# A change to a kernel

A Trainium2 kernel in raw Bass. Each change is traced through the code before it is run; then its result is given, and at the end why.

## The inputs

From the reference program:

~~~python
kernel_name = 'mk_xattn_ffn_d1_seqx_r4_30f332'
~~~

The reference program's inputs, by name, type and shape:

~~~text
x: float32 [8, 100, 256]
ctx_1024: float32 [8, 361, 256]
L0_xattn_Wq: float32 [256, 256]
L0_xattn_bq: float32 [256]
L0_xattn_Wk: float32 [256, 256]
L0_xattn_bk: float32 [256]
L0_xattn_Wv: float32 [256, 256]
L0_xattn_bv: float32 [256]
L0_xattn_Wo: float32 [256, 256]
L0_xattn_bo: float32 [256]
L0_ffn_router_w: float32 [256, 8]
L0_ffn_expert_bias: float32 [8]
L0_ffn_w1: float32 [8, 256, 256]
L0_ffn_w2: float32 [8, 256, 256]
L0_ffn_w3: float32 [8, 256, 256]
L0_ffn_sw1: float32 [256, 256]
L0_ffn_sw2: float32 [256, 256]
L0_ffn_sw3: float32 [256, 256]
~~~

## The kernel

This version passes the check below. Parts that the changes do not touch are left out, as marked.

~~~python
from contextlib import ExitStack
from typing import Any, NamedTuple
import numpy as np
import concourse.bass as bass
from concourse import mybir
F32 = mybir.dt.float32
F32R = mybir.dt.float32r
BF16 = mybir.dt.bfloat16
I32 = mybir.dt.int32
U32 = mybir.dt.uint32
ACT = mybir.ActivationFunctionType
ALU = mybir.AluOpType
AX_X = mybir.AxisListType.X
P = 128
BANK = 512
EPS = 1e-5
PARTS = 3
RUNS = [(0, 3), (1, 3), (2, 1)]
PASSES = [(0, 0), (1, 0), (0, 1)]
class Step(NamedTuple):
    pair: Any
    odd: int
    @property
    def n(self):
        return 2 * self.pair + self.odd
    def plus(self, k):
        return Step(self.pair + (self.odd + k) // 2, (self.odd + k) % 2)
def at(n):
    return Step(n // 2, n % 2)
def row(ap, n):
    return ap[bass.ds(n, 1)].rearrange("a r c -> (a r) c")
def wait_count(eng, sem, count):
    if isinstance(count, int) and count <= 0:
        return
    eng.wait_ge(sem, count)
def xattn_ffn(nc, x, ctx_in, wq, bq, wk, bk, wv, bv, wo, bo, router_w, expert_bias,
              w1, w2, w3, sw1, sw2, sw3, out):
    B, SQ, D = x.shape
    SK = ctx_in.shape[1]
    H = 16
    HD = D // H
    E, _, F = w1.shape
    KC = D // P
    FC = F // P
    TC = (SK + P - 1) // P
    SKP = TC * P
    LAST = SK - (TC - 1) * P
    SKE = SK + SK % 2
    HG = 4
    G = H // HG
    GQ = HG * SQ
    STACK = sum(k for _, k in RUNS) * HD
    ROWS = STACK + PARTS
    ONES = STACK // 32 * 32
    NT = B * SQ
    HALF = NT // 2
    HB = B // 2
    HM = H // KC
    SCALE = HD ** -0.5
    NW = 3
    S_BANKS = TC
    with ExitStack() as ctx:
        def sb(name, shape, dt=F32):
            return ctx.enter_context(nc.sbuf_tensor(name, shape, dt))
        def sem(name):
            return ctx.enter_context(nc.semaphore(name))
        ident = sb("ident", [P, P])
        identb = sb("identb", [P, P], BF16)
        half_neg = sb("half_neg", [P, B])
# ... lines 70 to 72 left out
        wkv_sb = sb("wkv_sb", [P, 2, KC, D])
        f32r_a = sb("f32r_a", [P, 2 * (2 * KC * D + KC * SKP)], F32R)
        def cut_a(offset, *dims):
            size = 1
            for n in dims:
                size *= n
            v = f32r_a[:, offset:offset + size]
            names = "abc"[:len(dims)]
            return v.rearrange(f"p ({' '.join(names)}) -> p {' '.join(names)}", **dict(zip(names, dims)))
# ... lines 82 to 98 left out
        qr = sb("qr", [P, KC, NT])
        qp = sb("qp", [P, PARTS, KC, NT], BF16)
        qst_all = sb("qst_all", [STACK, H, NT], BF16)
        cx = [sb(f"cx{i}", [P, TC, D]) for i in range(2)]
        ct_part = [cut_a(4 * KC * D + i * KC * SKP, KC, SKP) for i in range(2)]
        kf = sb("kf", [P, KC, SK])
        kr = sb("kr", [P, KC, SK])
        kp = sb("kp", [P, KC, PARTS, SK], BF16)
        kst = [sb(f"kst{i}", [ROWS, H, SKP], BF16) for i in range(2)]
        qst = [sb(f"qst{i}", [ROWS, H, SQ], BF16) for i in range(2)]
        vaug = [sb(f"vaug{i}", [P, TC, H, 2 * HD]) for i in range(2)]
        negm = sb("negm", [SQ, H])
        negm_r = sb("negm_r", [SQ, H])
        mp = [sb(f"mp{i}", [SQ, PARTS, HM], BF16) for i in range(2)]
        mts = [sb(f"mts{i}", [PARTS * HM, SQ], BF16) for i in range(2)]
        probs = [sb(f"probs{i}", [P, TC, GQ]) for i in range(2)]
        den = sb("den", [P, G * SQ])
        ctxn = sb("ctxn", [P, G * SQ])
# ... lines 117 to 123 left out
        biased = sb("biased", [SQ, B, E])
        top8 = sb("top8", [SQ, B, 8])
        top8_i = sb("top8_i", [SQ, B, 8], U32)
        top8_f = sb("top8_f", [SQ, B, 8])
        is_first = sb("is_first", [SQ, B, E])
        is_second = sb("is_second", [SQ, B, E])
        chosen = sb("chosen", [SQ, B, E])
        gate = sb("gate", [SQ, B, 1 + E])
        w_raw = [t[:, :, :].rearrange("p c t -> p (c t)")[:, 0:NW * KC * F].rearrange(
            "p (w c n) -> p w c n", w=NW, c=KC) for t in (xnT, qr)]
        w_part = [[sb(f"w_part{i}_{j}", [P, NW, KC, F], F32R) for j in range(2)] for i in range(2)]
        sil, hm = (qf[:, :, :].rearrange("p c t -> p (c t)")[:, i * FC * HALF:(i + 1) * FC * HALF].rearrange(
            "p (m t) -> p m t", m=FC) for i in range(2))
        h_part = [[cut_a((2 * i + j) * FC * HALF, FC, HALF) for j in range(2)] for i in range(2)]
        q_dram = nc.dram_tensor("q_parts", [PARTS, D, NT], BF16, kind="Internal").ap()
        k_dram = [nc.dram_tensor(f"k_parts{i}", [KC, HM, HD, PARTS, SK], BF16, kind="Internal").ap() for i in range(2)]
        bank = [ctx.enter_context(nc.psum_tensor(f"bank{i}", [P, BANK], F32)) for i in range(8)]
        s_bank = bank[0:3]
        o_bank = bank[3]
        m_bank = bank[4:6]
        mt_bank = [bank[3][0:PARTS * HM, G * SQ:G * SQ + SQ // 2].bitcast(BF16),
                   bank[4][0:PARTS * HM, 0:SQ // 2].bitcast(BF16)]
        g_bank = bank[6:8]
        up_bank = [bank[0:2], bank[2:4]]
        y_bank = [bank[4:6], bank[6:8]]
        s_ones = sem("ident_base")
        s_ident = sem("ident_ready")
        s_const = sem("consts_ready")
        s_kones = sem("k_stack_ones")
        s_step = sem("shift_chain")
        s_nrm = sem("norm_chain")
        s_apart = sem("wait_apart")
        s_iota = sem("iota_ready")
        d_x = sem("x_in")
        d_wkv = [sem("wk_in"), sem("wv_in")]
        d_wq = sem("wq_in")
        d_bias = sem("bias_in")
        d_late = sem("late_consts_in")
        s_wkv_hi = sem("wkv_hi_ready")
        s_wkv_lo = sem("wkv_lo_ready")
        s_vec = sem("vector_chain")
        s_gp = sem("pool_chain")
        s_var = sem("var_ready")
# ... lines 167 to 170 left out
        s_q_mm = sem("q_projected")
        s_qf = sem("qf_ready")
        s_qp = sem("q_parts_ready")
        d_q = [sem(f"q_parts_stored{i}") for i in range(2)]
        d_qst = [sem(f"q_stack_in{i}") for i in range(2)]
        d_cx = [sem(f"ctx_in{i}") for i in range(2)]
        s_ct_mm = sem("ctx_transposed")
        s_ct_hi = sem("ctxT_hi_ready")
        s_ct_lo = sem("ctxT_lo_ready")
        s_k_mm = sem("k_projected")
        s_k_ev = sem("k_evacuated")
        s_v_mm = sem("v_projected")
        s_v_ev = sem("v_evacuated")
        s_kp = sem("k_parts_ready")
        d_k = [sem(f"k_parts_stored_m{m}") for m in range(KC)]
# ... lines 186 to 189 left out
        s_m_mm = sem("max_scores_done")
        s_m_rd = sem("max_reduced")
        s_mp = sem("shift_parts_ready")
        s_mt_mm = sem("shift_transposed")
        s_mt_ev = sem("shift_evacuated")
        d_shift = [[sem(f"shift{i}_in_m{m}") for m in range(KC)] for i in range(2)]
        s_s_mm = sem("scores_done")
# ... lines 197 to 199 left out
        s_o_mm = sem("attn_out_done")
        s_o_ev = sem("attn_out_added")
        s_xn2 = sem("xn2_ready")
        s_x2_mm = sem("xn2_transposed")
# ... lines 204 to 223 left out
        PV0 = 2
        O0 = 2
        ACC0 = B
        block = ctx.enter_context(nc.Block())
        def half_batches(half):
            return range(half * HB, half * HB + HB)
        @block.sync
        def _(sp):
            def load_ctx(b):
                wait_count(sp, s_ct_mm, KC * (b.n - 1))
                sp.dma_start(cx[b.odd][:, 0:TC - 1, :], row(ctx_in, b.n)[0:(TC - 1) * P, :].rearrange(
                    "(c p) d -> p c d", p=P)).then_inc(d_cx[b.odd], 16)
                sp.dma_start(cx[b.odd][0:LAST, TC - 1, :], row(ctx_in, b.n)[(TC - 1) * P:SK, :]).then_inc(d_cx[b.odd], 16)
            def stack_k(b):
                for m in range(KC):
                    sp.wait_ge(s_kp, KC * b.n + m + 1)
                    sp.dma_start(k_dram[b.odd][m].rearrange("h d k t -> (h d) k t"), kp[:, m, :, :]).then_inc(d_k[m], 16)
                for m in range(KC):
                    sp.wait_ge(d_k[m], 16 * (b.n + 1))
                    sp.sem_inc(s_apart, 1)
                    if not (isinstance(b.pair, int) and b.n < 2):
                        sp.wait_ge(s_s_mm, TC * (G * (b.n - 2) + G // KC * (m + 1)))
                        sp.sem_inc(s_apart, 1)
                    first = 0
                    for _, parts in RUNS:
                        sp.dma_start(kst[b.odd][first:first + parts * HD, m * HM:(m + 1) * HM, 0:SK],
                                     k_dram[b.odd][m][:, :, 0:parts, :].rearrange("h d k t -> (d k) h t")
                                     ).then_inc(d_kst[b.odd][m], 16)
# ... lines 252 to 265 left out
            def load_expert(s, first, second, third):
                wait_count(sp, s_w_lo, s.n - 1)
                for i, w in enumerate((first, second, third)):
                    sp.dma_start(w_raw[s.odd][:, i, :, :], w.rearrange("(c p) n -> p c n", p=P)).then_inc(d_w[s.odd], 16)
# ... lines 270 to 278 left out
            sp.wait_ge(s_const, 6)
            for j in range(HG):
                rows = slice(32 * j + HD, 32 * j + 2 * HD)
                sp.dma_start(wo_pad[rows, :, :],
                             wo.rearrange("(g j d) n -> j d g n", j=HG, d=HD)[j]).then_inc(d_late, 16)
                sp.dma_start(bv_pad[rows, :], bv.rearrange("(g j d) -> j d g", j=HG, d=HD)[j],
                             allow_slow_non_contiguous=True).then_inc(d_late, 16)
            sp.dma_start(bo_row[:, :], bo.rearrange("(a n) -> a n", a=1)).then_inc(d_late, 16)
# ... lines 287 to 296 left out
            def iteration(i, load=True, stack=True):
                if load:
                    load_ctx(i.plus(3))
                if stack:
                    stack_k(i.plus(2))
# ... lines 302 to 318 left out
        def _(gp):
            gp.memset(ident[:, :], 0.0).then_inc(s_ones, 1)
            gp.memset(identb[:, :], 0.0).then_inc(s_ones, 1)
            gp.wait_ge(s_ones, 2)
            for t in (ident, identb):
                gp.affine_select(out=t[:, :], in_=t[:, :], compare_op=ALU.not_equal, fill=1.0, base=0,
                                 pattern=[[-1, P]], channel_multiplier=1).then_inc(s_ident, 1)
            gp.memset(half_neg[:, :], -0.5).then_inc(s_gp, 1)
            pair_of_ones = float(np.array([0x3F803F80], np.uint32).view(np.float32)[0])
            for i in range(2):
                gp.memset(kst[i][:, :, SK:SKP], 0.0).then_inc(s_kones, 1)
            gp.wait_ge(s_kones, 2)
            for i in range(2):
# ... lines 332 to 335 left out
            for i in range(2):
                v = vaug[i][:, TC - 1, :, :].rearrange("p h d -> p (h d)")
                gp.affine_select(out=v, in_=v, compare_op=ALU.is_ge, fill=0.0, base=LAST - 1,
                                 pattern=[[0, 2 * D]], channel_multiplier=-1).then_inc(s_gp, 1)
# ... lines 340 to 343 left out
            def split_k(b):
                for m in range(KC):
                    n = 2 * (KC * b.n + m) + 3
                    gp.wait_ge(s_k_ev, KC * b.n + m + 1)
                    gp.tensor_tensor(kr[:, m, :], kf[:, m, :], kp[:, m, 0, :], ALU.subtract).then_inc(s_gp, 1)
                    gp.wait_ge(s_gp, n + 1)
                    wait_count(gp, d_k[m], 16 * b.n)
                    gp.sem_inc(s_apart, 1)
                    gp.tensor_copy(kp[:, m, 1, :], kr[:, m, :]).then_inc(s_gp, 1)
                    gp.wait_ge(s_gp, n + 2)
                    gp.tensor_tensor(kp[:, m, 2, :], kr[:, m, :], kp[:, m, 1, :], ALU.subtract).then_inc(s_kp, 1)
# ... lines 355 to 359 left out
            def cut_weights(s):
                gp.wait_ge(s_w_hi, s.n + 1)
                wait_count(gp, s_dn, 2 * (s.n - 1))
                gp.tensor_tensor(w_part[s.odd][1][:, :, :, :], w_raw[s.odd][:, :, :, :],
                                 w_part[s.odd][0][:, :, :, :].bitcast(F32), ALU.subtract).then_inc(s_w_lo, 1)
            def cut_hidden(s, cut_next=True):
                for half in range(2):
                    if half == 1 and cut_next:
                        cut_weights(s.plus(1))
                    u = 2 * s.n + half
                    gp.wait_ge(s_h_hi, u + 1)
                    wait_count(gp, s_dn, u - 1)
                    gp.tensor_tensor(h_part[half][1][:, :, :], hm[:, :, :],
                                     h_part[half][0][:, :, :].bitcast(F32), ALU.subtract).then_inc(s_h_lo, 1)
            cut_weights(at(0))
            for n, batches in enumerate(LN2):
                cols = slice(batches[0], batches[-1] + 1)
                gp.wait_ge(s_var, n + 2)
                gp.tensor_tensor(rstd[:, cols], var_eps[:, cols], half_neg[0:SQ, cols], ALU.pow).then_inc(s_rstd, 1)
            cut_hidden(at(0))
            with gp.Fori(0, E // 2 - 1) as pair:
                for odd in range(2):
                    cut_hidden(Step(pair, odd).plus(1))
            cut_hidden(at(E - 1))
            cut_hidden(at(E), cut_next=False)
        @block.scalar
        def _(act):
            act.sem_inc(s_exp, EXP0)
            q_bank = [bank[4:6], bank[0:2]]
            def ctx_hi(b):
                wait_count(act, s_v_mm, 2 * b.n)
                for c in range(KC):
                    act.wait_ge(s_ct_mm, KC * b.n + c + 1)
                    act.activation(ct_part[0][:, c, :], g_bank[c][:, 0:SKP], ACT.Copy).then_inc(s_ct_hi, 1)
            def query(half):
                cols = slice(half * HALF, (half + 1) * HALF)
                for c in range(KC):
                    act.wait_ge(s_xt_mm, KC * half + c + 1)
                    act.activation(xnT[:, c, cols], bank[2 * half + c][:, 0:HALF], ACT.Copy).then_inc(s_xt, 1)
                for m in range(KC):
                    act.wait_ge(s_q_mm, KC * half + m + 1)
                    act.activation(qf[:, m, cols], q_bank[half][m][:, 0:HALF], ACT.Identity, bias=bq_col[:, m:m + 1])
                    act.activation(qp[:, 0, m, cols], q_bank[half][m][:, 0:HALF], ACT.Identity,
                                   bias=bq_col[:, m:m + 1]).then_inc(s_qf, 1)
            def evacuate_k(b, m):
                wait_count(act, s_kp, KC * (b.n - 1) + m + 1)
                wait_count(act, d_k[m], 16 * b.n)
                act.wait_ge(s_k_mm, KC * b.n + m + 1)
                act.activation(kf[:, m, :], g_bank[m][:, 0:SK], ACT.Identity, bias=bk_col[:, m:m + 1])
                act.activation(kp[:, m, 0, :], g_bank[m][:, 0:SK], ACT.Identity,
                               bias=bk_col[:, m:m + 1]).then_inc(s_k_ev, 1)
            def evacuate_v(b):
                wait_count(act, s_pv, G * (b.n - 1) + PV0)
                act.wait_ge(s_v_mm, 2 * b.n + 1)
                act.activation(vaug[b.odd][:, 0:TC - 1, :, HD:2 * HD],
                               g_bank[0][:, 0:(TC - 1) * D].rearrange("p (c h d) -> p c h d", h=H, d=HD),
                               ACT.Copy).then_inc(s_v_ev, 1)
                act.wait_ge(s_v_mm, 2 * b.n + 2)
                act.activation(vaug[b.odd][0:LAST, TC - 1, :, HD:2 * HD],
                               g_bank[1][0:LAST, 0:D].rearrange("p (h d) -> p h d", d=HD),
                               ACT.Copy).then_inc(s_v_ev, 1)
            def stack_q(b):
                wait_count(act, s_s_mm, G * TC * (b.n - 1))
                act.activation(qst[b.odd][0:STACK, :, :],
                               qst_all[:, :, bass.ds(b.n * SQ, SQ)], ACT.Copy).then_inc(s_qst, 1)
            def stack_shift(b, m):
                act.wait_ge(s_mt_mm, KC * b.n + m + 1)
                if not (isinstance(b.pair, int) and b.n == 0):
                    before = b.plus(-1)
                    act.wait_ge(d_shift[before.odd][m], 16 * (before.pair + 1))
                act.activation(mts[m][:, :], mt_bank[m], ACT.Copy).then_inc(s_mt_ev, 1)
                act.wait_ge(s_mt_ev, KC * b.n + m + 1)
                act.dma_start(qst[b.odd][STACK:ROWS, m * HM:(m + 1) * HM, :], mts[m][:, :]).then_inc(d_shift[b.odd][m], 16)
            def exponentials(b, g, stack_next=False):
                act.wait_ge(s_pv, G * b.n + g - 1 + PV0)
                for c in range(TC):
                    act.wait_ge(s_s_mm, TC * (G * b.n + g) + c + 1)
                    act.activation(probs[g % 2][:, c, :], s_bank[c][:, 0:GQ], ACT.Exp, scale=SCALE).then_inc(s_exp, 1)
                    if c == 1 and stack_next:
                        stack_shift(b.plus(1), 0)
            def weights_hi(s):
                act.wait_ge(d_w[s.odd], 16 * NW * (s.pair + 1))
                wait_count(act, s_dn, 2 * (s.n - 1))
                act.activation(w_part[s.odd][0][:, :, :, :], w_raw[s.odd][:, :, :, :], ACT.Copy).then_inc(s_w_hi, 1)
            def xn2_hi(half):
                for c in range(KC):
                    act.wait_ge(s_x2_mm, KC * half + c + 1)
                    act.activation(xT_part[0][:, c, half * HALF:(half + 1) * HALF], m_bank[c][:, 0:HALF],
                                   ACT.Copy).then_inc(s_x2_hi, 1)
            ctx_hi(at(0))
            for i in range(2):
                act.wait_ge(d_wkv[i], 16)
                act.activation(wkv_part[0][:, i, :, :], wkv_sb[:, i, :, :], ACT.Copy).then_inc(s_wkv_hi, 1)
            act.wait_ge(d_bias, 32)
            for m in range(KC):
                evacuate_k(at(0), m)
            query(0)
            act.wait_ge(s_gp, 3)
            evacuate_v(at(0))
            ctx_hi(at(1))
            for m in range(KC):
                evacuate_k(at(1), m)
            query(1)
            act.wait_ge(d_qst[0], 16 * STACK // HD)
            stack_q(at(0))
            stack_q(at(1))
            def iteration(i, project=True, maxima=True):
                if maxima:
                    evacuate_v(i.plus(1))
                stack_shift(i, 1)
                if project:
                    ctx_hi(i.plus(2))
                for g in range(G):
                    exponentials(i, g, stack_next=maxima and g == G - 1)
                    if g == 2 and not maxima:
                        xn2_hi(0)
                    if g == 0 and project:
                        for m in range(KC):
                            evacuate_k(i.plus(2), m)
                if project:
                    stack_q(i.plus(2))
            stack_shift(at(0), 0)
            iteration(at(0))
            act.wait_ge(d_qst[1], 16 * STACK // HD)
            with act.Fori(0, B // 2 - 2) as pair:
                iteration(Step(pair, 0).plus(1))
                iteration(Step(pair, 1).plus(1))
            iteration(at(B - 3))
            weights_hi(at(0))
            act.wait_ge(d_late, 16 * (2 * HG + 3))
            act.activation(rw_part[0][:, :, :], rw_sb[:, :, :], ACT.Copy).then_inc(s_rw_hi, 1)
            iteration(at(B - 2), project=False)
            iteration(at(B - 1), project=False, maxima=False)
            def expert_half(s, half, cut_next=True):
                if half == 1 and cut_next:
                    weights_hi(s.plus(1))
                u = 2 * s.n + half
                wait_count(act, s_hm, FC * u)
                for m in range(FC):
                    act.wait_ge(s_up, FC * u + m + 1)
                    act.activation(sil[:, m, :], up_bank[m][0][:, 0:HALF], ACT.Silu).then_inc(s_sil, 1)
                act.wait_ge(s_hm, FC * (u + 1))
                wait_count(act, s_dn, u - 1)
                act.activation(h_part[half][0][:, :, :], hm[:, :, :], ACT.Copy).then_inc(s_h_hi, 1)
            def expert(s, cut_next=True):
                for half in range(2):
                    expert_half(s, half, cut_next)
            expert_half(at(0), 0)
            xn2_hi(1)
            expert_half(at(0), 1)
            act.wait_ge(s_lg, 1)
            act.activation(ex[:, :, :], logits[:, :, :], ACT.Exp).then_inc(s_ex, 1)
            with act.Fori(0, E // 2 - 1) as pair:
                for odd in range(2):
                    expert(Step(pair, odd).plus(1))
            expert(at(E - 1))
            expert(at(E), cut_next=False)
        @block.tensor
        def _(pe):
            def ctx_transposes(b):
                pe.wait_ge(d_cx[b.odd], 32 * (b.pair + 1))
                for c in range(KC):
                    wait_count(pe, s_v_ev, 2 * b.n - 1 + c)
                    for t in range(TC):
                        mm = pe.transpose(g_bank[c][:, t * P:(t + 1) * P], cx[b.odd][:, t, c * P:(c + 1) * P], ident[:, :])
                    mm.then_inc(s_ct_mm, 1)
            def project_k(b, m):
                if m == 0:
                    pe.wait_ge(s_ct_lo, KC * (b.n + 1))
                n = 0
                for c in range(KC):
                    for wi, ci in PASSES:
                        mm = pe.matmul(g_bank[m][:, 0:SKE], wkv_part[wi][:, 0, c, m * P:(m + 1) * P],
                                       ct_part[ci][:, c, 0:SKE], start=(n == 0), stop=(n == KC * len(PASSES) - 1))
                        n += 1
                mm.then_inc(s_k_mm, 1)
            def project_v(b, frees):
                for t in range(TC):
                    if t == 0:
                        pe.wait_ge(*frees[0])
                    if t == TC - 1:
                        pe.wait_ge(*frees[1])
                    dst = g_bank[0][:, t * D:(t + 1) * D] if t < TC - 1 else g_bank[1][:, 0:D]
                    n = 0
                    for c in range(KC):
                        for ci, wi in PASSES:
                            mm = pe.matmul(dst, ct_part[ci][:, c, t * P:(t + 1) * P], wkv_part[wi][:, 1, c, :],
                                           start=(n == 0), stop=(n == KC * len(PASSES) - 1))
                            n += 1
                    if t >= TC - 2:
                        mm.then_inc(s_v_mm, 1)
            def max_scores(b, h):
                wait_count(pe, s_m_rd, H * b.n + h - 1)
                pe.matmul(m_bank[h % 2][0:SQ, 0:SK], qst[b.odd][0:STACK, h, :], kst[b.odd][0:STACK, h, 0:SK],
                          start=True, stop=True).then_inc(s_m_mm, 1)
            def shift_transpose(b, m):
                pe.wait_ge(s_mp, KC * b.n + m + 1)
                wait_count(pe, s_mt_ev, KC * (b.n - 1) + m + 1)
                pe.sem_inc(s_apart, 1)
                pe.transpose(mt_bank[m], mp[m][:, :, :].rearrange("q s h -> q (s h)"),
                             identb[0:SQ, 0:SQ]).then_inc(s_mt_mm, 1)
            def scores(b, g, c):
                pe.wait_ge(s_exp, TC * (G * b.n + g) + c + 1 - TC + EXP0)
                for j in range(HG):
                    h = HG * g + j
                    mm = pe.matmul(s_bank[c][:, j * SQ:(j + 1) * SQ], kst[b.odd][0:ROWS, h, c * P:(c + 1) * P],
                                   qst[b.odd][0:ROWS, h, :], start=True, stop=True)
                mm.then_inc(s_s_mm, 1)
            def context(b, g):
                for c in range(TC):
                    pe.wait_ge(s_exp, TC * (G * b.n + g) + c + 1 + EXP0)
                    for j in range(HG):
                        mm = pe.matmul(o_bank[32 * j:32 * j + 32, g * SQ:(g + 1) * SQ],
                                       vaug[b.odd][:, c, HG * g + j, :], probs[g % 2][:, c, j * SQ:(j + 1) * SQ],
                                       start=(c == 0), stop=(c == TC - 1))
                mm.then_inc(s_pv, 1)
            def attn_out(b, bank_free, groups=range(G)):
                if groups[0] == 0:
                    pe.wait_ge(s_norm, b.n + 1)
                    pe.wait_ge(*bank_free)
                for g in groups:
                    mm = pe.matmul(g_bank[0][0:SQ, 0:D], ctxn[:, g * SQ:(g + 1) * SQ], wo_pad[:, g, :],
                                   start=(g == 0), stop=(g == G - 1))
                if groups[-1] == G - 1:
                    mm.then_inc(s_o_mm, 1)
            pe.sem_inc(s_pv, PV0)
            pe.wait_ge(s_ident, 2)
            q_bank = [bank[4:6], bank[0:2]]
            def query(half):
                pe.wait_ge(s_xn, HB * (half + 1))
                for c in range(KC):
                    for j, b in enumerate(half_batches(half)):
                        mm = pe.transpose(bank[2 * half + c][:, j * SQ:(j + 1) * SQ], xn[:, b, c * P:(c + 1) * P],
                                          ident[0:SQ, 0:SQ])
                    mm.then_inc(s_xt_mm, 1)
                pe.wait_ge(d_wq, 16)
                pe.wait_ge(s_xt, KC * (half + 1))
                for m in range(KC):
                    for c in range(KC):
                        mm = pe.matmul(q_bank[half][m][:, 0:HALF], wq_sb[:, c, m * P:(m + 1) * P],
                                       xnT[:, c, half * HALF:(half + 1) * HALF], start=(c == 0), stop=(c == KC - 1))
                    mm.then_inc(s_q_mm, 1)
            ctx_transposes(at(0))
            pe.wait_ge(s_wkv_lo, 1)
            for m in range(KC):
                project_k(at(0), m)
            query(0)
            pe.wait_ge(s_wkv_lo, 2)
            project_v(at(0), [(s_k_ev, 1), (s_k_ev, 2)])
            ctx_transposes(at(1))
            for m in range(KC):
                project_k(at(1), m)
            query(1)
            pe.wait_ge(d_late, 16 * (2 * HG + 3))
            for g in range(G):
                mm = pe.matmul(o_bank[0:1, 0:D], bv_pad[:, g:g + 1], wo_pad[:, g, :], start=(g == 0), stop=(g == G - 1))
            mm.then_inc(s_bias_mm, 1)
            pe.wait_ge(s_qf, 2 * KC)
            pe.wait_ge(s_qst, 1)
            for m in range(KC):
                pe.wait_ge(d_kst[0][m], 16 * len(RUNS))
                for h in range(m * HM, (m + 1) * HM):
                    max_scores(at(0), h)
            pe.wait_ge(s_bias, 1)
            shift_transpose(at(0), 0)
            def xn2_transposes(half):
                pe.wait_ge(s_xn2, HB * (half + 1))
                if half == 0:
                    pe.wait_ge(s_m_rd, H * B)
                    pe.wait_ge(s_mt_ev, KC * B)
                for c in range(KC):
                    for j, b in enumerate(half_batches(half)):
                        mm = pe.transpose(m_bank[c][:, j * SQ:(j + 1) * SQ], xn[:, b, c * P:(c + 1) * P], ident[0:SQ, 0:SQ])
                    mm.then_inc(s_x2_mm, 1)
            def iteration(i, project=True, maxima=True, before=True):
                if before:
                    pe.wait_ge(s_mt_ev, KC * i.n + 1)
                    context(i.plus(-1), G - 1)
                if maxima:
                    project_v(i.plus(1), [(s_o_ev, i.n - 1 + O0), (s_k_ev, KC * (i.n + 2))])
                shift_transpose(i, 1)
                if project:
                    ctx_transposes(i.plus(2))
                for g in range(G):
                    if g % (G // KC) == 0:
                        pe.wait_ge(d_shift[i.odd][g // (G // KC)], 16 * (i.pair + 1))
                    if maxima and g % (G // KC) == 0:
                        m = g // (G // KC)
                        pe.wait_ge(d_kst[i.plus(1).odd][m], 16 * len(RUNS) * (i.plus(1).pair + 1))
                        if g == 0:
                            pe.wait_ge(s_qst, i.n + 2)
                            pe.wait_ge(s_mt_ev, KC * (i.n + 1))
                    def maximum(j):
                        if maxima:
                            max_scores(i.plus(1), HG * g + j)
                    scores(i, g, 0)
                    maximum(0)
                    if g == 0:
                        scores(i, g, 1)
                        maximum(1)
                        scores(i, g, 2)
                        if project:
                            project_k(i.plus(2), 0)
                        maximum(2)
                        if project:
                            project_k(i.plus(2), 1)
                        maximum(3)
                        continue
                    if g == 1:
                        if before:
                            pe.wait_ge(s_norm, i.n)
                        pe.wait_ge(s_v_ev, 2 * (i.n + 1))
                    context(i, g - 1)
                    scores(i, g, 1)
                    maximum(1)
                    if g == G - 1 and maxima:
                        shift_transpose(i.plus(1), 0)
                    if g == 2 and before:
                        attn_out(i.plus(-1), (s_k_ev, KC * (i.n + 2) + 1) if project else
                                 (s_v_ev, 2 * B) if maxima else (s_o_ev, B - 2 + O0), range(2))
                    scores(i, g, 2)
                    maximum(2)
                    if g == 2 and before:
                        attn_out(i.plus(-1), None, range(2, G))
                        if not maxima:
                            xn2_transposes(0)
                    maximum(3)
            iteration(at(0), before=False)
            with pe.Fori(0, B // 2 - 2) as pair:
                iteration(Step(pair, 0).plus(1))
                iteration(Step(pair, 1).plus(1))
            iteration(at(B - 3))
            iteration(at(B - 2), project=False)
            iteration(at(B - 1), project=False, maxima=False)
            context(at(B - 1), G - 1)
            def logits(half):
                for b in half_batches(half):
                    n = 0
                    for c in range(KC):
                        for xi, wi in PASSES:
                            mm = pe.matmul(g_bank[1][0:SQ, b * E:(b + 1) * E], xT_part[xi][:, c, b * SQ:(b + 1) * SQ],
                                           rw_part[wi][:, c, :], start=(n == 0), stop=(n == KC * len(PASSES) - 1))
                            n += 1
                mm.then_inc(s_lg_mm, 1)
            def up_chunk(s, half, m):
                u = 2 * s.n + half
                wait_count(pe, s_hm, FC * (u - 1) + m + 1)
                for w in range(2):
                    n = 0
                    for c in range(KC):
                        for wi, xi in PASSES:
                            mm = pe.matmul(up_bank[m][w][:, 0:HALF], w_part[s.odd][wi][:, w, c, m * P:(m + 1) * P],
                                           xT_part[xi][:, c, half * HALF:(half + 1) * HALF],
                                           start=(n == 0), stop=(n == KC * len(PASSES) - 1))
                            n += 1
                mm.then_inc(s_up, 1)
            def up(s, half):
                if half == 0:
                    pe.wait_ge(s_w_lo, s.n + 1)
                for m in range(FC):
                    up_chunk(s, half, m)
            def down(s, half):
# ... lines 722 to 724 left out
                for j in range(HB):
                    n = 0
                    for c in range(FC):
                        for hi, wi in PASSES:
                            mm = pe.matmul(y_bank[half][j // 2][0:SQ, (j % 2) * D:(j % 2 + 1) * D],
                                           h_part[half][hi][:, c, j * SQ:(j + 1) * SQ], w_part[s.odd][wi][:, 2, c, :],
                                           start=(n == 0), stop=(n == FC * len(PASSES) - 1))
                            n += 1
                mm.then_inc(s_dn, 1)
            pe.wait_ge(s_x2_lo, KC)
            pe.wait_ge(s_rw_lo, 1)
            logits(0)
            pe.wait_ge(s_w_lo, 1)
            pe.wait_ge(s_exp, TC * G * B + EXP0)
            up_chunk(at(0), 0, 0)
            attn_out(at(B - 1), (s_o_ev, B - 1 + O0))
            up_chunk(at(0), 0, 1)
            xn2_transposes(1)
# ... lines 743 to 746 left out
            pe.wait_ge(s_lg, 1)
            pe.wait_ge(s_o_ev, B + O0)
            with pe.Fori(0, E // 2) as pair:
                for odd in range(2):
# ... lines 751 to 757 left out
        def _(ve):
            chain = [0]
            def link(ins):
                chain[0] += 1
                ins.then_inc(s_vec, 1)
                ve.wait_ge(s_vec, chain[0])
            ve.sem_inc(s_o_ev, O0)
            for i in range(2):
                ve.memset(cx[i][:, TC - 1, :], 0.0).then_inc(s_const, 1)
            ve.memset(bv_pad[:, :], 0.0).then_inc(s_const, 1)
            for i in range(2):
                ve.memset(vaug[i][:, :, :, :], 1.0).then_inc(s_const, 1)
            ve.memset(wo_pad[:, :, :], 0.0).then_inc(s_const, 1)
            def row_stats(b):
                r = x_all[:, bass.ds(b, 1), :].rearrange("q a d -> q (a d)")
                return ve.bn_stats(stats[:, bass.ds(b, 1), :].rearrange("q a s -> q (a s)"), r)
            def var_and_eps(batches):
                first, last = batches[0], batches[-1]
                for b in batches:
                    ins = row_stats(b)
                link(ins)
                for b in batches:
                    ins = ve.bn_aggr(mv[:, b, :], stats[:, b, :])
                link(ins)
                ve.tensor_scalar(var_eps[:, first:last + 1], mv[:, first:last + 1, 1], EPS, None, ALU.add).then_inc(s_var, 1)
            def normalise_x(ready, round_, batches):
                ve.wait_ge(s_rstd, round_)
                for b in batches:
                    ve.tensor_scalar(xn[:, b, :], x_all[:, b, :], mv[:, b, 0:1], rstd[:, b:b + 1],
                                     ALU.subtract, ALU.mult).then_inc(ready, 1)
            def cut_query(half):
                cols = slice(half * HALF, (half + 1) * HALF)
                ve.wait_ge(s_qf, KC * (half + 1))
                link(ve.tensor_tensor(qr[:, :, cols], qf[:, :, cols], qp[:, 0, :, cols], ALU.subtract))
                link(ve.tensor_copy(qp[:, 1, :, cols], qr[:, :, cols]))
                ve.tensor_tensor(qp[:, 2, :, cols], qr[:, :, cols], qp[:, 1, :, cols], ALU.subtract).then_inc(s_qp, 1)
            def ctx_lo(b):
                for c in range(KC):
                    ve.wait_ge(s_ct_hi, KC * b.n + c + 1)
                    ve.tensor_tensor(ct_part[1][:, c, :], g_bank[c][:, 0:SKP],
                                     ct_part[0][:, c, :].bitcast(F32), ALU.subtract).then_inc(s_ct_lo, 1)
            def reduce_max(b, h):
                ve.wait_ge(s_m_mm, H * b.n + h + 1)
                ve.tensor_reduce(negm[:, h:h + 1], m_bank[h % 2][0:SQ, 0:SK], AX_X, ALU.max,
                                 negate=True).then_inc(s_m_rd, 1)
            def cut_shift(b, m, step):
                n = 3 * (KC * b.n + m)
                heads = slice(m * HM, (m + 1) * HM)
                if step == 0:
                    ve.wait_ge(s_m_rd, H * b.n + (m + 1) * HM)
                    wait_count(ve, s_mt_mm, KC * (b.n - 1) + m + 1)
                    ve.tensor_copy(mp[m][:, 0, :], negm[:, heads]).then_inc(s_step, 1)
                elif step == 1:
                    ve.wait_ge(s_step, n + 1)
                    ve.tensor_tensor(negm_r[:, heads], negm[:, heads], mp[m][:, 0, :], ALU.subtract).then_inc(s_step, 1)
                elif step == 2:
                    ve.wait_ge(s_step, n + 2)
                    ve.tensor_copy(mp[m][:, 1, :], negm_r[:, heads]).then_inc(s_step, 1)
                else:
                    ve.wait_ge(s_step, n + 3)
                    ve.tensor_tensor(mp[m][:, 2, :], negm_r[:, heads], mp[m][:, 1, :], ALU.subtract).then_inc(s_mp, 1)
            def maxima_and_shifts(b, between=None):
                for h in range(H):
                    reduce_max(b, h)
                    if HM <= h < HM + 4:
                        cut_shift(b, 0, h - HM)
                    if h == H - 4 and between:
                        between()
                for step in range(4):
                    cut_shift(b, 1, step)
            def denominators(b, half):
                n = 2 * b.n
                if half == 0:
                    ve.wait_ge(s_pv, G * (b.n + 1) + PV0)
                    ve.sem_inc(s_apart, 1)
                    ve.stream_shuffle(den[:, :], o_bank[:, 0:G * SQ],
                                      [i % HD for i in range(32)]).then_inc(s_nrm, 1)
                    ve.wait_ge(s_nrm, n + 1)
                cols = slice(half * G * SQ // 2, (half + 1) * G * SQ // 2)
                ins = ve.reciprocal(den[:, cols], den[:, cols])
                if half:
                    ins.then_inc(s_nrm, 1)
            def normalise(b):
                ve.wait_ge(s_nrm, 2 * b.n + 2)
                wait_count(ve, s_o_mm, b.n)
                ve.tensor_tensor(ctxn[:, :], o_bank[:, 0:G * SQ], den[:, :], ALU.mult).then_inc(s_norm, 1)
            def add_attn_out(b):
                ve.wait_ge(s_o_mm, b.n + 1)
                row = x_all[:, bass.ds(b.n, 1), :].rearrange("q a d -> q (a d)")
                ve.tensor_tensor(row, g_bank[0][0:SQ, 0:D], row, ALU.add).then_inc(s_o_ev, 1)
            def weights_lo(i):
                ve.wait_ge(s_wkv_hi, i + 1)
                ve.tensor_tensor(wkv_part[1][:, i, :, :], wkv_sb[:, i, :, :], wkv_part[0][:, i, :, :].bitcast(F32),
                                 ALU.subtract).then_inc(s_wkv_lo, 1)
# ... lines 852 to 862 left out
            maxima_and_shifts(at(0))
            def iteration(i, project=True, maxima=True, before=True):
                if before:
                    denominators(i.plus(-1), 0)
                if project:
                    ctx_lo(i.plus(2))
                if before:
                    denominators(i.plus(-1), 1)
                    normalise(i.plus(-1))
                if maxima:
                    maxima_and_shifts(i.plus(1), (lambda: add_attn_out(i.plus(-1))) if before else None)
            iteration(at(0), before=False)
# ... lines 875 to 877 left out
            iteration(at(B - 3))
            iteration(at(B - 2), project=False)
            iteration(at(B - 1), project=False, maxima=False)
            def xn2_lo(half):
                cols = slice(half * HALF, (half + 1) * HALF)
                for c in range(KC):
                    ve.wait_ge(s_x2_hi, KC * half + c + 1)
                    ve.tensor_tensor(xT_part[1][:, c, cols], m_bank[c][:, 0:HALF], xT_part[0][:, c, cols].bitcast(F32),
                                     ALU.subtract).then_inc(s_x2_lo, 1)
            def hidden(s, half):
                u = 2 * s.n + half
                wait_count(ve, s_h_lo, u)
                for m in range(FC):
                    ve.wait_ge(s_sil, FC * u + m + 1)
                    ve.tensor_tensor(hm[:, m, :], up_bank[m][1][:, 0:HALF], sil[:, m, :], ALU.mult).then_inc(s_hm, 1)
            ve.wait_ge(s_o_ev, HB + O0)
            var_and_eps(LN2[0])
            ve.wait_ge(d_late, 16 * (2 * HG + 3))
            ve.wait_ge(s_rw_hi, 1)
            ve.tensor_tensor(rw_part[1][:, :, :], rw_sb[:, :, :], rw_part[0][:, :, :].bitcast(F32),
# ... lines 898 to 903 left out
            xn2_lo(0)
            ve.wait_ge(s_o_ev, B - 1 + O0)
            var_and_eps(LN2[1])
            denominators(at(B - 1), 0)
# ... lines 908 to 910 left out
            add_attn_out(at(B - 1))
            ve.wait_ge(s_o_ev, B + O0)
            ve.sem_inc(s_acc, ACC0)
            var_and_eps(LN2[2])
# ... lines 915 to 918 left out
            def wide(t):
                return t.unsqueeze(2).to_broadcast([SQ, B, E])
            ve.wait_ge(s_lg_mm, 2)
            lg = g_bank[1][0:SQ, 0:B * E].rearrange("q (b e) -> q b e", e=E)
            link(ve.tensor_reduce(rowmax[:, :], lg, AX_X, ALU.max))
            ve.tensor_tensor(logits[:, :, :], lg, wide(rowmax[:, :]), ALU.subtract).then_inc(s_lg, 1)
# ... lines 925 to 942 left out
            def add_expert(s, half):
                ve.wait_ge(s_dn, 2 * s.n + half + 1)
                for j, b in enumerate(half_batches(half)):
                    y = y_bank[half][j // 2][0:SQ, (j % 2) * D:(j % 2 + 1) * D]
                    ve.wait_ge(s_acc, ACC0 + B * (s.n - 1) + b + 1)
                    ve.scalar_tensor_tensor(x_all[:, b, :], y, gate[:, b, bass.ds(s.n, 1)], x_all[:, b, :],
                                            ALU.mult, ALU.add).then_inc(s_acc, 1)
# ... lines 950 to 958 left out
_INS = ['x', 'ctx_1024', 'L0_xattn_Wq', 'L0_xattn_bq', 'L0_xattn_Wk', 'L0_xattn_bk', 'L0_xattn_Wv', 'L0_xattn_bv',
        'L0_xattn_Wo', 'L0_xattn_bo', 'L0_ffn_router_w', 'L0_ffn_expert_bias', 'L0_ffn_w1', 'L0_ffn_w2', 'L0_ffn_w3',
        'L0_ffn_sw1', 'L0_ffn_sw2', 'L0_ffn_sw3']
def kernel(**inputs):
# ... lines 963 to 968 left out
    for name in _INS:
        a = _np.ascontiguousarray(inputs[name])
        arrays[f"in_{name}_dram"] = a
        args.append(nc.dram_tensor(f"in_{name}_dram", a.shape, _mybir.dt.from_np(a.dtype), kind="ExternalInput").ap())
    shape = _np.shape(inputs['x'])
    args.append(nc.dram_tensor("out_0_dram", shape, _mybir.dt.float32, kind="ExternalOutput").ap())
# ... lines 975 to 978 left out
~~~

## The check

Each version is built for the chip and then run in the instruction-level simulator with its race detector on. The run must end, and the outputs must be finite and agree with the reference within bounds. A version can fail by a data race, a semaphore race, a deadlock, NaN or inf, wrong values, a read of memory that it has not written, or a refusal by the build. The simulator fills memory that was never written with NaN and refuses most reads of bytes that still belong to an earlier tile. The race detector takes semaphore waits and drains, with what follows from them, as order. Queue order serves between TensorE's matmuls and transposes, except in the row-tile case below; on another engine it does not order a compute instruction's write after an earlier compute instruction's read, whatever the distance. It also counts as data races, when nothing orders them, two engines on one PSUM bank and 32-partition quadrant, reads included; two matmuls from different row tiles of one tiling mode into one bank and quadrant; and two Pool instructions in which different Q7 cores both read or both write the same 16 partitions, the cores being counted from each operand's start partition. A wait on an engine's compute instruction covers its earlier compute instructions. Most reads of SBUF or PSUM bytes last written under another tensor's name are refused, padding included.

## Change 1, to the kernel above

~~~diff
--- before.py
+++ after.py
@@ -142,7 +142,7 @@
         o_bank = bank[3]
         m_bank = bank[4:6]
         mt_bank = [bank[3][0:PARTS * HM, G * SQ:G * SQ + SQ // 2].bitcast(BF16),
-                   bank[4][0:PARTS * HM, 0:SQ // 2].bitcast(BF16)]
+                   bank[0][0:PARTS * HM, 0:SQ // 2].bitcast(BF16)]
         g_bank = bank[6:8]
         up_bank = [bank[0:2], bank[2:4]]
         y_bank = [bank[4:6], bank[6:8]]
@@ -390,7 +390,7 @@
                 wait_count(act, s_v_mm, 2 * b.n)
                 for c in range(KC):
                     act.wait_ge(s_ct_mm, KC * b.n + c + 1)
-                    act.activation(ct_part[0][:, c, :], g_bank[c][:, 0:SKP], ACT.Copy).then_inc(s_ct_hi, 1)
+                    act.activation(ct_part[0][:, c, :], m_bank[c][:, 0:SKP], ACT.Copy).then_inc(s_ct_hi, 1)
             def query(half):
                 cols = slice(half * HALF, (half + 1) * HALF)
                 for c in range(KC):
@@ -464,11 +464,11 @@
             stack_q(at(0))
             stack_q(at(1))
             def iteration(i, project=True, maxima=True):
-                if maxima:
-                    evacuate_v(i.plus(1))
                 stack_shift(i, 1)
                 if project:
                     ctx_hi(i.plus(2))
+                if maxima:
+                    evacuate_v(i.plus(1))
                 for g in range(G):
                     exponentials(i, g, stack_next=maxima and g == G - 1)
                     if g == 2 and not maxima:
@@ -518,14 +518,15 @@
         def _(pe):
             def ctx_transposes(b):
                 pe.wait_ge(d_cx[b.odd], 32 * (b.pair + 1))
+                wait_count(pe, s_m_rd, H * b.n)
                 for c in range(KC):
-                    wait_count(pe, s_v_ev, 2 * b.n - 1 + c)
                     for t in range(TC):
-                        mm = pe.transpose(g_bank[c][:, t * P:(t + 1) * P], cx[b.odd][:, t, c * P:(c + 1) * P], ident[:, :])
+                        mm = pe.transpose(m_bank[c][:, t * P:(t + 1) * P], cx[b.odd][:, t, c * P:(c + 1) * P], ident[:, :])
                     mm.then_inc(s_ct_mm, 1)
             def project_k(b, m):
                 if m == 0:
                     pe.wait_ge(s_ct_lo, KC * (b.n + 1))
+                wait_count(pe, s_v_ev, 2 * b.n - 1 + m)
                 n = 0
                 for c in range(KC):
                     for wi, ci in PASSES:
@@ -533,8 +534,8 @@
                                        ct_part[ci][:, c, 0:SKE], start=(n == 0), stop=(n == KC * len(PASSES) - 1))
                         n += 1
                 mm.then_inc(s_k_mm, 1)
-            def project_v(b, frees):
-                for t in range(TC):
+            def project_v(b, frees, chunks=range(TC)):
+                for t in chunks:
                     if t == 0:
                         pe.wait_ge(*frees[0])
                     if t == TC - 1:
@@ -606,6 +607,7 @@
             query(0)
             pe.wait_ge(s_wkv_lo, 2)
             project_v(at(0), [(s_k_ev, 1), (s_k_ev, 2)])
+            pe.wait_ge(s_qf, KC)
             ctx_transposes(at(1))
             for m in range(KC):
                 project_k(at(1), m)
@@ -632,14 +634,19 @@
                         mm = pe.transpose(m_bank[c][:, j * SQ:(j + 1) * SQ], xn[:, b, c * P:(c + 1) * P], ident[0:SQ, 0:SQ])
                     mm.then_inc(s_x2_mm, 1)
             def iteration(i, project=True, maxima=True, before=True):
+                frees = [(s_o_ev, i.n - 1 + O0), (s_k_ev, KC * (i.n + 2))]
+                if maxima:
+                    project_v(i.plus(1), frees, [0])
+                if project:
+                    ctx_transposes(i.plus(2))
                 if before:
                     pe.wait_ge(s_mt_ev, KC * i.n + 1)
                     context(i.plus(-1), G - 1)
                 if maxima:
-                    project_v(i.plus(1), [(s_o_ev, i.n - 1 + O0), (s_k_ev, KC * (i.n + 2))])
+                    project_v(i.plus(1), frees, [1])
                 shift_transpose(i, 1)
-                if project:
-                    ctx_transposes(i.plus(2))
+                if maxima:
+                    project_v(i.plus(1), frees, range(2, TC))
                 for g in range(G):
                     if g % (G // KC) == 0:
                         pe.wait_ge(d_shift[i.odd][g // (G // KC)], 16 * (i.pair + 1))
@@ -648,23 +655,21 @@
                         pe.wait_ge(d_kst[i.plus(1).odd][m], 16 * len(RUNS) * (i.plus(1).pair + 1))
                         if g == 0:
                             pe.wait_ge(s_qst, i.n + 2)
-                            pe.wait_ge(s_mt_ev, KC * (i.n + 1))
                     def maximum(j):
                         if maxima:
                             max_scores(i.plus(1), HG * g + j)
+                    if g == 0:
+                        pe.wait_ge(s_mt_ev, KC * (i.n + 1))
+                        for c in range(TC):
+                            scores(i, g, c)
+                        if project:
+                            for m in range(KC):
+                                project_k(i.plus(2), m)
+                        for j in range(HG):
+                            maximum(j)
+                        continue
                     scores(i, g, 0)
                     maximum(0)
-                    if g == 0:
-                        scores(i, g, 1)
-                        maximum(1)
-                        scores(i, g, 2)
-                        if project:
-                            project_k(i.plus(2), 0)
-                        maximum(2)
-                        if project:
-                            project_k(i.plus(2), 1)
-                        maximum(3)
-                        continue
                     if g == 1:
                         if before:
                             pe.wait_ge(s_norm, i.n)
@@ -794,7 +799,7 @@
             def ctx_lo(b):
                 for c in range(KC):
                     ve.wait_ge(s_ct_hi, KC * b.n + c + 1)
-                    ve.tensor_tensor(ct_part[1][:, c, :], g_bank[c][:, 0:SKP],
+                    ve.tensor_tensor(ct_part[1][:, c, :], m_bank[c][:, 0:SKP],
                                      ct_part[0][:, c, :].bitcast(F32), ALU.subtract).then_inc(s_ct_lo, 1)
             def reduce_max(b, h):
                 ve.wait_ge(s_m_mm, H * b.n + h + 1)
~~~

### Trace

1. Hunks in order.
- `mt_bank[1]` moves from `bank[4]` to `bank[0]`.
- ACT `ctx_hi` reads `m_bank[c]` (banks 4, 5) instead of `g_bank[c]` (banks 6, 7).
- ACT `iteration` puts `evacuate_v(i.plus(1))` after `stack_shift(i, 1)` and `ctx_hi`.
- PE `ctx_transposes` writes `m_bank[c]`. It drops the `s_v_ev` wait and gains `wait_count(pe, s_m_rd, H * b.n)`.
- PE `project_k` gains `wait_count(pe, s_v_ev, 2 * b.n - 1 + m)`.
- `project_v` takes `chunks`.
- The prologue gains `pe.wait_ge(s_qf, KC)` before `ctx_transposes(at(1))`.
- PE `iteration` splits `project_v` into [0], [1] and the rest, with `ctx_transposes(i+2)` after the first piece.
- At g == 0 all scores come first, then `project_k`, then the maxima. The wait on `s_mt_ev` at `KC * (i.n + 1)` still stands before the scores, now also when `maxima` is False.
- DVE `ctx_lo` reads `m_bank[c]`.

2. `mt_bank[1]` in bank 0. Can the transpose hit an unread score? In iteration i >= 1, `context(i.plus(-1), G - 1)` waits for `s_exp` up to the c = 2 exponential of (i-1, 3), which covers the c = 0 read of bank 0, and it stands before `shift_transpose(i, 1)`. At i = 0 bank 0 was last used by `q_bank[1][0]`, and `pe.wait_ge(s_qf, 2 * KC)` covers ACT's reads. Afterwards `scores(i, 0, 0)` writes bank 0 behind `s_mt_ev >= KC * (i.n + 1)`, which is the evacuation of m = 1: counts 2i+1 for m = 0 and 2i+2 for m = 1. The bank is ordered in both directions.

3. `g_bank` reuse. `project_k(b, 0)` needs the first evacuation of V(b-1). `s_v_ev` stands at 2(b-1)+1 = 2b-1 after it and 2b after the second; m = 0 waits 2b-1 and m = 1 waits 2b. For b = 0 the values -1 and 0 are skipped, and for b = 1 they are 1 and 2, which ACT posts in `evacuate_v(at(0))`. These counts match.

4. Early `project_v(i+1, frees, [0])`. Bank 6 was last filled by `project_k(i+1, 0)` or by `attn_out(i-2)`. At i = 1 the wait is `s_o_ev >= 2`, met by `ve.sem_inc(s_o_ev, O0)` alone. Does anything else order it after `evacuate_k(at(2), 0)`? `scores(0, 3, 2)` waited for the exponential (0, 2, 2), which follows that evacuation on ACT, and a wait on an engine's compute instruction covers its earlier compute instructions. At i >= 2, `s_o_ev >= i-1+2` is the add of batch i-2, which follows `attn_out`'s own wait on `s_k_ev`. No fault lies here.

5. The new wait in `ctx_transposes`: what value does `s_m_rd` hold when PE reaches it? The only printed increment is DVE `reduce_max`: `.then_inc(s_m_rd, 1)`, one per head, after `ve.wait_ge(s_m_mm, H * b.n + h + 1)`. `s_m_mm` is raised only by PE in `max_scores`.
- `ctx_transposes(at(0))`: the count is 16 * 0 = 0, so `wait_count` skips it.
- `ctx_transposes(at(1))` in the prologue: the count is 16 * 1 = 16, a plain int above zero, so PE waits for `s_m_rd >= 16`.

6. Which PE instructions before that point feed `s_m_rd`? The prologue order is `ctx_transposes(at(0))`, `project_k(at(0))`, `query(0)`, `project_v(at(0))`, `pe.wait_ge(s_qf, KC)`, `ctx_transposes(at(1))`. The first `max_scores(at(0), h)` is in the loop after `query(1)` and `pe.wait_ge(s_qst, 1)`, later on the same queue. PE therefore has posted no `s_m_mm`, DVE's `reduce_max(at(0), 0)` waits for `s_m_mm >= 1`, and `s_m_rd` stays at 0. PE stands before the very instructions it waits for.

7. Could an initial offset on `s_m_rd`, like `EXP0` or `PV0`, sit in the left-out DVE lines? The printed consumers rule it out. `max_scores` waits `H * b.n + h - 1`, `cut_shift` waits `H * b.n + (m + 1) * HM`, and `xn2_transposes` waits `H * B`. All are exact counts from zero and protect bank reads or, in `cut_shift`, the read of `negm` in the passing code, so 16 extra would void them, and the diff adds no increment.

8. A later trip for confirmation. Iteration(0) calls `ctx_transposes(at(2))` with a count of 32, when only `max_scores(at(0))` has been issued, giving at most 16. In iteration i the wait asks 16(i+2) while batches 0..i give 16(i+1); the maxima of i+1 come later in that iteration. The middle trips and the last projecting one (i = B - 3) ask for one batch too many in the same way.

9. Remaining places, briefly. ACT's order `stack_shift(i,1)`, `ctx_hi(i+2)`, `evacuate_v(i+1)` needs `s_v_mm >= 2(i+2)`, posted by PE's chunks 1 and 2 before any wait on `s_v_ev` for i+1, so that reorder makes no cycle of its own. In the prologue, `pe.wait_ge(s_qf, KC)` is met by `query(0)` on ACT, whose inputs PE has already issued, and it covers the reads of banks 4 and 5.

10. Weighing. The bank moves and the split projection trace as ordered. The wait on `s_m_rd` at `H * b.n` is one batch ahead of what PE has issued, and it stops PE at `ctx_transposes(at(1))` on every schedule. ACT then sticks in `ctx_hi(at(1))` on `s_ct_mm`, and DVE cannot progress past its own waits. No race found comes before it. The forecast is a hang in the prologue.

Verdict before the run: it deadlocks (chance of passing: 2 in 100).

### Result

The version deadlocked.

~~~text
DeadlockException: Deadlock detected!
simulate(): machine quiescent with 32 timeline(s) still parked — deadlock:
  core 0 I-105: parked on SemWait { wait: SyncWait { sync_type: semaphore, id: 139, ant_name: Some("k_parts_ready"), wait_mode: sem_ge_imm, wait_value: Some(3), wait_reg: None }, receive_overhead_ns: 0 }
  core 0 I-1354: parked on SemWait { wait: SyncWait { sync_type: semaphore, id: 150, ant_name: Some("max_reduced"), wait_mode: sem_ge_imm, wait_value: Some(16), wait_reg: None }, receive_overhead_ns: 29 }
  core 0 I-3439: parked on SemWait { wait: SyncWait { sync_type: semaphore, id: 133, ant_name: Some("ctxT_hi_ready"), wait_mode: sem_ge_imm, wait_value: Some(3), wait_reg: None }, receive_overhead_ns: 7 }
[cut]
~~~

## Trying a fix

Steps 5 and 6 found this fault. `max_reduced` at 16 is PE's `s_m_rd` wait in `ctx_transposes(at(1))`. `ctxT_hi_ready` at 3 is DVE's `ctx_lo(at(1))`, and `k_parts_ready` at 3 is SP's `stack_k(at(1))`; both stand downstream. The count must cover batches through b - 2, hence `H * (b.n - 1)`.

~~~diff
--- before.py
+++ after.py
@@ -519,5 +519,5 @@
             def ctx_transposes(b):
                 pe.wait_ge(d_cx[b.odd], 32 * (b.pair + 1))
-                wait_count(pe, s_m_rd, H * b.n)
+                wait_count(pe, s_m_rd, H * (b.n - 1))
                 for c in range(KC):
                     for t in range(TC):
~~~

Batch 1 now skips the wait, with `s_qf` and `s_ct_lo` guarding banks 4 and 5. Iteration i asks for 16(i+1), exactly the maxima already issued, so all reads of both banks are covered. `project_k` waits for `s_ct_lo` before the next maxima overwrite them. The risk is a fault in the moved banks or split projection that the early hang hid; their counts trace as ordered. Chance of passing: 87 in 100.

The patched version passed the check.

The run confirms that the new count ends the deadlock and that the moved banks and split projection pass together; no run tested those hunks alone, and the patched version was not run on a chip. The patch cures the fault and gives up no part of the change. The calls `ctx_lo(at(1))` and `stack_k(at(1))` stand in left-out lines, a guess from the counts.

## Why change 1 failed

The deciding rule comes from the code: a wait may ask only for what instructions not behind it can produce. Before the change the transposes wrote `g_bank`, and `s_v_ev` at 2b-1 and 2b protected it, counts that evacuations of batch b-1 could supply.

A chip would hang too (not run): the Trainium skill's page "Debugging Trainium Hangs" names unsatisfiable semaphore waits as a cause.

The trace in hindsight. The forecast before the first run was right, by the real cause. Steps 5 and 6 decided it; recounted, both hold, as do step 8's 32 against 16 and step 3's 2b-1 and 2b.

Step 7 rested partly on left-out DVE lines and argued from consumers that `s_m_rd` has no offset; the parked wait on 16 settles that for 16 or more. Step 6 is right that `reduce_max(at(0), 0)` waits for `s_m_mm`, but the parked wait on `s_ct_hi` at 3 fits only `ctx_lo(at(1))`, so DVE had likely stopped before it reached `reduce_max`. The patched version changes only the one wait and passes, which supports steps 2, 3, 4 and 9 under the simulator.

To carry over. When a buffer moves to banks guarded by another semaphore, recompute the new wait's count at its first call and in a middle iteration, and check that nothing which that count needs, on any engine, stands behind the wait or depends on what stands behind it.
